# A change to a kernel

A Trainium2 kernel in raw Bass. Each change is traced through the code before it is run; then its result is given, and at the end why.

## The inputs

From the reference program:

~~~python
kernel_name = 'mk_gnn_preln_d2_gnn_r8_7c23f2'
~~~

The reference program's inputs, by name, type and shape:

~~~text
x: float32 [1250, 512]
src: int32 [20000]
dst: int32 [20000]
edge_attr_64: float32 [20000, 64]
L0_gnn_eps: float32 []
L0_gnn_W1: float32 [512, 1024]
L0_gnn_b1: float32 [1024]
L0_gnn_g1: float32 [1024]
L0_gnn_be1: float32 [1024]
L0_gnn_W2: float32 [1024, 512]
L0_gnn_b2: float32 [512]
L0_gnn_g2: float32 [512]
L0_gnn_be2: float32 [512]
L1_gnn_W1: float32 [1088, 512]
L1_gnn_b1: float32 [512]
L1_gnn_W2: float32 [512, 512]
L1_gnn_b2: float32 [512]
L1_gnn_W3: float32 [1024, 512]
L1_gnn_b3: float32 [512]
L1_gnn_W4: float32 [512, 512]
L1_gnn_b4: float32 [512]
L1_gnn_gamma: float32 [512]
L1_gnn_beta: float32 [512]
~~~

## The kernel

This version passes the check below. Parts that the changes do not touch are left out, as marked.

~~~python
from contextlib import ExitStack
import concourse.bass as bass
from concourse import mybir
ALU = mybir.AluOpType
ACT = mybir.ActivationFunctionType
F32 = mybir.dt.float32
F32R = mybir.dt.float32r
I32 = mybir.dt.int32
AX = mybir.AxisListType
P = 128
NODES, DIM, HID0, EDGE_DIM = 1250, 512, 1024, 64
EDGES = 20000
NT = -(-NODES // P)
NP = NT * P
KD = DIM // P
KH = HID0 // P
GROUP = 4
RING = 4
TILES = -(-EDGES // (GROUP * RING * P)) * GROUP * RING
GROUPS = TILES // GROUP
PAIRS = TILES // 2
R_LOW, R_EXTRA, R_NEXT, R_WRAP, R_WORDS = range(5)
R_USED = 3
PW = 2 * P
EDGE_PAIRS = -(-EDGES // PW)
LAST = (EDGE_PAIRS - 1) // 2
SLOTS = 4
BLOCKS = 4
BW = NP // BLOCKS
# ... lines 30 to 39 left out
def gnn_kernel(nc, x, src_cols, dst_cols, dst_rows, edge_attr_t, eps, cols, rows, w01, w02,
               w1, w2, w3, w4, out):
    ctx = ExitStack()
    with ctx:
        place = [nc.sbuf_base + (-nc.sbuf_base) % 64]
        def sb(name, shape, dt=F32, at=None):
            size = 4
            for n in shape[1:]:
                size *= n
            if at is None:
                at = place[0]
                place[0] += size + (-size) % 32
            return nc.alloc_sbuf_tensor_at(name, shape, dt, offset=at), at + size + (-size) % 32
        X, _ = sb("x_nodes", [P, NT, DIM])
        h_at = place[0]
        H, agg_at = sb("h_nodes", [P, NT, DIM])
        AGG, _ = sb("agg_nodes", [P, NT, DIM])
        t1_at = place[0]
        T1, _ = sb("act_t", [P, KD, NP])
        h1t_at = place[0]
        H1T, _ = sb("hidden_t", [P, KH, NP])
# ... lines 61 to 65 left out
        W2_HI, _ = sb("w2_hi", [P, KD, DIM], F32R)
        W2_LO, _ = sb("w2_lo", [P, KD, DIM], F32R)
        WE_HI, _ = sb("we_hi", [P, DIM], F32R)
        WE_LO, w2_end = sb("we_lo", [P, DIM], F32R)
        b2_at = place[0]
        B2_R, _ = sb("b2_parts", [P, DIM], F32R)
        ONES_R, _ = sb("ones", [P, P], F32R)
        ROWS, _ = sb("rows", [P, 5, DIM])
        IDENT, _ = sb("ident", [P, P])
# ... lines 75 to 85 stand in the diff
        XHOT_R, _ = sb("onehot_extra_r", [P, 2, P], F32R, at=xhot_at)
        COLS, _ = sb("cols", [P, NCOLS])
        STATS, _ = sb("stats", [P, NT, 6])
        BSTATS, _ = sb("bn_stats", [P, KH, 6 * BLOCKS])
        MV, _ = sb("bn_mean_var", [P, KH, 2])
        LN_MV, _ = sb("ln_mean_var", [P, NT, 2])
        NBIAS, _ = sb("ln_bias", [P, NT])
        RSTD, _ = sb("rstd", [P, NT])
        TMP, _ = sb("tmp", [P, 5, NT])
        SCALE, _ = sb("bn_scale", [P, KH])
        SHIFT, _ = sb("bn_shift", [P, KH])
        EPS1, _ = sb("eps1", [P, 1])
        CONST, _ = sb("consts", [P, 2])
        PLACE, _ = sb("partition", [P, 1])
        iota_at = place[0]
        IOTA, _ = sb("iota", [P, NP])
        W4, at = sb("w4", [P, KD, DIM], at=iota_at)
        XWORK_0, at = sb("mish3_work_0", [P, 2, BW], at=at)
        XWORK_1, _ = sb("mish3_work_1", [P, 2, BW], at=b2_at)
        XWORK = (XWORK_0[:, :, :], XWORK_1[:, :, :])
# ... lines 106 to 122 stand in the diff
        W01_LO, _ = sb("w01_lo", [P, KD, HID0], F32R, at=wa_at)
        W01_HI, at = sb("w01_hi", [P, KD, HID0], F32R, at=w2_at)
        assert at <= w2_end
        W02_LO, _ = sb("w02_lo", [P, KH, DIM], F32R, at=wb_at)
        W02_HI, at = sb("w02_hi", [P, KH, DIM], F32R, at=agg_at)
        assert at <= t1_at
        Z0_HI, _ = sb("z0_t_hi", [P, KD, NP], F32R, at=t1_at)
        Z0_LO, _ = sb("z0_t_lo", [P, KD, NP], F32R, at=h_at)
        H1_LO, _ = sb("hidden_lo", [P, KH, NP], F32R, at=h1t_at)
        H1_HIGHS = [sb(f"hidden_hi_{n}", [P, KH // 2, NP], F32R, at=at)[0] for n, at in enumerate((h_at, w2_at))]
# ... lines 133 to 135 left out
        HT_HI, _ = sb("h_t_hi", [P, KD, NP], F32R, at=t1_at)
        HT_LO, _ = sb("h_t_lo", [P, KD, NP], F32R, at=h1t_at + 4 * KD * NP)
        W1_LO, _ = sb("w1_lo", [P, 2 * KD, DIM], F32R, at=wa_at)
        W1_HI, _ = sb("w1_hi", [P, 2 * KD, DIM], F32R, at=wb_at)
        PST, _ = sb("p_stage", [P, NT, DIM], at=h1t_at)
        EA, at = sb("mish1_work", [P, KD, PW], at=t1_at)
        EB, at = sb("mish2_work", [P, 2, DIM], at=at)
        HF, at = sb("h_full", [P, KD, PW], at=at)
        MSG, at = sb("message", [P, 2, DIM], at=at)
        MSG_HI, at = sb("message_hi", [P, 2, DIM], F32R, at=at)
        assert at <= h1t_at
        GP, at = sb("gather_pq", [P, 2 * SLOTS, DIM], at=h1t_at)
        AT_RAW, at = sb("edge_attr", [P, 2, PW], at=at)
        AT_R, at = sb("edge_attr_parts", [P, 2, PW], F32R, at=at)
        assert at <= h1t_at + 4 * KD * NP
        H_HI, at = sb("h_hi", [P, 2, KD, PW], F32R, at=h1t_at + 4 * KD * NP)
        H_LO, at = sb("h_lo", [P, 2, KD, PW], F32R, at=at)
        MSG_LO, at = sb("message_lo", [P, 2, DIM], F32R, at=at)
        assert at <= h1t_at + 4 * KH * NP
        HN_HI, _ = sb("hn_t_hi", [P, KD, NP], F32R, at=t1_at)
        HN_LO, _ = sb("hn_t_lo", [P, KD, NP], F32R, at=h1t_at)
        AG_HI, _ = sb("agg_t_hi", [P, KD, NP], F32R, at=h1t_at + 4 * KD * NP)
        AG_LO, at = sb("agg_t_lo", [P, KD, NP], F32R, at=w2_at)
        assert at <= w2_end
        W3_HI, _ = sb("w3_hi", [P, 2 * KD, DIM], F32R, at=wa_at)
        W3_LO, _ = sb("w3_lo", [P, 2 * KD, DIM], F32R, at=wb_at)
        UT, _ = sb("u_t", [P, KD, NP], at=agg_at)
        BANKS = ctx.enter_context(nc.psum_tensor("banks", [P, 8, 512], F32))
        Z1, SEG, Z2 = BANKS[:, 0:2, :], BANKS[:, 2:4, :], BANKS[:, 4:8, :]
        TR = BANKS[:, 0:4, :]
        Z1v = Z1[:, :, :].rearrange("p b (c e) -> p (b c) e", c=2)
# ... lines 167 to 173 stand in the diff
        x_in = [sem(f"x_in{g}") for g in range(LG)]
        split_in, w1_in, w3_in, w4_in = (sem(n) for n in ("split_in", "w1_in", "w3_in", "w4_in"))
        range_out, range_in, ranges_in, range_ready = (sem(n) for n in
            ("range_out", "range_in", "ranges_in", "range_ready"))
        pool_const, dve_const, dve_chain = (sem(n) for n in ("pool_const", "dve_const", "dve_chain"))
        var_ready, std_ready, h_ready, h_stored = (sem(n) for n in
# ... lines 180 to 186 stand in the diff
        xhot_ready, xseg_done, xagg_done = sem("xhot_ready"), sem("xseg_done"), sem("xagg_done")
        tr_done = sem("tr_done")
        w3_hi, w3_lo, ag_hi, ag_lo, hn_hi, hn_lo = (sem(n) for n in
            ("w3_hi_made", "w3_lo_made", "ag_hi_made", "ag_lo_made", "hn_hi_made", "hn_lo_made"))
        mm_done, mm_moved = sem("mm_done"), sem("mm_moved")
        bn_ready, bn_applied = sem("bn_ready"), sem("bn_applied")
        w01_hi, w01_lo, w02_hi, w02_lo, w1_hi, w1_lo = (sem(n) for n in
            ("w01_hi_made", "w01_lo_made", "w02_hi_made", "w02_lo_made", "w1_hi_made", "w1_lo_made"))
        z0_hi, z0_lo, h1_hi, h1_lo, ht_hi, ht_lo = (sem(n) for n in
            ("z0_hi_made", "z0_lo_made", "h1_hi_made", "h1_lo_made", "ht_hi_made", "ht_lo_made"))
        q_moved, p_stored, q_stored = sem("q_moved"), sem("p_stored"), sem("q_stored")
        attr_in = [sem(f"attr_in{j}") for j in range(2)]
        attr_hi, attr_ready = sem("attr_hi"), sem("attr_ready")
        z1_done, a_exp, a_sq, a_ln, a_r, h_hi, h_lo = (sem(n) for n in
            ("z1_done", "a_exp", "a_sq", "a_ln", "a_r", "h_hi", "h_lo"))
        h_full = [sem(f"h_full_{h}") for h in range(2)]
        z2_done = sem("z2_done")
        b_exp, b_sq, b_ln, b_r, msg_full, msg_hi, msg_lo = (sem(n) for n in
            ("b_exp", "b_sq", "b_ln", "b_r", "msg_full", "msg_hi", "msg_lo"))
        u_bias, u_exp, u_cut, u_sq, u_ln, u_r, u_ready = (sem(n) for n in
            ("u_bias", "u_exp", "u_cut", "u_sq", "u_ln", "u_r", "u_ready"))
        y_done, y_moved, out_ready, out_stored = (sem(n) for n in
            ("y_done", "y_moved", "out_ready", "out_stored"))
        block = ctx.enter_context(nc.Block())
        def range_words(row, word, n):
            return RANGE[0:1, bass.ds(R_WORDS * row + word, n)]
        def live(s):
            return not isinstance(s, int) or 0 <= s < EDGE_PAIRS
        def after(s, first):
            return not isinstance(s, int) or s >= first
        TR_R2 = NT
        VAR_BN1 = LG
        VAR_BN2 = VAR_BN1 + KH
# ... lines 220 to 225 stand in the diff
        MM_2 = BLOCKS * KH
        MM_PQ = MM_2 + BLOCKS * KD
# ... lines 228 to 234 stand in the diff
            sp.dma_start(SRC[:, :], src_cols).then_inc(idx_in, 16)
# ... lines 236 to 245 stand in the diff
                sp.wait_ge(h_ready, b)
                sp.dma_start(h_tab[a * P:b * P, :].rearrange("(t p) d -> p t d", p=P), H[:, a:b, :]).then_inc(h_stored, 16)
            for c in range(KD):
                sp.wait_ge(agg_done, SUMS0 + RING + 2 * c)
                sp.dma_start(WA0[:, c, :], w01[c * P:(c + 1) * P, :]).then_inc(w01_in, 16)
            for c in range(KD):
                sp.wait_ge(agg_done, SUMS0 + RING + 2 * (KD + c))
                sp.dma_start(WB[:, 2 * c:2 * c + 2, :], w02[2 * c * P:2 * (c + 1) * P, :].rearrange("(k p) n -> p k n", p=P)).then_inc(w02_in, 16)
            sp.wait_ge(agg_done, SUMS0 + RING + 4 * KD)
            sp.dma_start(ROWS[:, :, :], rows.partition_broadcast(P)).then_inc(rows_in, 16)
# ... lines 256 to 261 left out
            for nt in range(NT):
                sp.wait_ge(mm_moved, FREE + MM_PQ + nt + 1)
                sp.dma_start(p_tab[nt * P:(nt + 1) * P, :], PST[:, nt, :]).then_inc(p_stored, 16)
# ... lines 265 to 275 left out
            with sp.Fori(1, 1 + 2 * KD) as i:
                attributes(i)
                sp.dma_start(WB[:, bass.ds(i - 1, 1), :].rearrange("p o n -> p (o n)"),
                             w3[bass.ds((i - 1) * P, P), :]).then_inc(w3_in, 16)
            with sp.Fori(1 + 2 * KD, EDGE_PAIRS // 2) as i:
                attributes(i)
            attributes(EDGE_PAIRS // 2, EDGE_PAIRS % 2)
# ... lines 283 to 290 left out
        def _(pool):
# ... lines 292 to 294 left out
            pool.wait_ge(pool_const, 2)
            nc.gpsimd.affine_select(out=IDENT[:, :], in_=IDENT[:, :], compare_op=ALU.not_equal, fill=1.0,
                                    base=0, pattern=[[-1, P]], channel_multiplier=1).then_inc(pool_const, 1)
# ... lines 298 to 327 stand in the diff
            pool.wait_ge(w02_hi, 1)
            nc.gpsimd.tensor_tensor(W02_LO[:, :, :], WB[:, :, :], W02_HI[:, :, :].bitcast(F32), ALU.subtract).then_inc(w02_lo, 1)
# ... lines 330 to 370 stand in the diff
                nc.gpsimd.tensor_copy(W3_HI[:, c, :], WB[:, c, :]).then_inc(w3_hi, 1)
                pool.wait_ge(w3_hi, n + 1)
                nc.gpsimd.tensor_tensor(W3_LO[:, c, :], WB[:, c, :], W3_HI[:, c, :].bitcast(F32), ALU.subtract).then_inc(w3_lo, 1)
        @block.tensor
        def _(pe):
            extras = pe.alloc_register("pe_extras")
            pe.reg_mov(extras, 1)
            more = pe.alloc_register("pe_more")
            def load_extra(row):
                pe.load(more, range_words(row, R_EXTRA, 1))
                return pe.snap(more, min_val=0, max_val=NT - 1)
            def segment_sum(bank, hots, rows):
                for j, (hot, row) in enumerate(zip(hots, rows)):
                    mm = pe.matmul(bank, hot, row, start=(j == 0), stop=(j == len(hots) - 1))
                return mm
            def extra_tiles(more_tiles, bank, hots, rows):
                with pe.If(more_tiles > 0):
                    with pe.Fori(0, more_tiles) as _:
                        n = pe.snap(extras)
                        pe.wait_ge(xagg_done, n)
                        pe.wait_ge(xhot_ready, n + 1)
                        segment_sum(bank, hots, rows).then_inc(xseg_done, 1)
                        pe.reg_add(extras, extras, 1)
            pe.wait_ge(range_in, 16)
            def rows0(g):
                return [ROWS0[:, g, j, :] for j in range(GROUP)]
            def segment0(i, g):
                n = RING * i + g
                pe.wait_ge(gat0[g], 16 * GROUP * (i + 1))
                pe.wait_ge(hot_ready, n + 1)
# ... lines 401 to 407 stand in the diff
            segment0(0, 0)
            with pe.Fori(0, GROUPS // RING - 1) as i:
                groups0(i, False)
            groups0(GROUPS // RING - 1, True)
            freed = []
            def transposes(source, ready, count, moved, base, back=False):
                for nt in range(NT):
                    n = len(freed)
                    pe.wait_ge(ready, count(nt))
                    if n >= 4:
                        pe.wait_ge(*freed[n - 4])
                    for c in range(KD):
                        view = source[:, c, nt * P:(nt + 1) * P] if back else source[:, nt, c * P:(c + 1) * P]
                        mm = pe.transpose(TR[:, n % 4, c * P:(c + 1) * P], view, IDENT[:, :])
                    mm.then_inc(tr_done, 1)
                    freed.append((moved, base + nt + 1))
            def product_t(base, weights, acts, kn, on, ready, count):
                def terms(k, o, b):
                    bank = Z2[:, bass.ds(b, 1), 0:BW].rearrange("p o n -> p (o n)")
                    nodes = bass.ds(b * BW, BW)
                    for n, (w, a) in enumerate(((0, 1), (1, 0), (0, 0))):
                        mm = pe.matmul(bank, weights[w][:, k, o * P:(o + 1) * P], acts[a](k)[:, nodes],
                                       start=(k == 0 and n == 0), stop=(k == kn - 1 and n == 2), skip_group_check=True)
                    return mm
                for k in range(kn):
                    pe.wait_ge(ready, count(k))
                    for b in range(BLOCKS):
                        if k == 0:
                            pe.wait_ge(mm_moved, base + b + 1)
                        mm = terms(k, 0, b)
                        if k == kn - 1:
                            mm.then_inc(mm_done, 1)
                for o in range(1, on):
                    with pe.Fori(0, BLOCKS) as b:
                        pe.wait_ge(mm_moved, base + BLOCKS * o + b + 1)
                        for k in range(kn):
                            mm = terms(k, o, b)
# ... lines 445 to 456 left out
            for part, moved, base in ((0, mm_moved, FREE + MM_PQ), (1, q_moved, 0)):
                for nt in range(NT):
# ... lines 459 to 461 left out
                    for k in range(KD):
                        for a, w in ((HT_LO, W1_HI), (HT_HI, W1_LO), (HT_HI, W1_HI)):
                            mm = pe.matmul(Z2[:, 2 * part + nt % 2, :], a[:, k, nt * P:(nt + 1) * P], w[:, KD * part + k, :],
# ... lines 465 to 468 left out
            def z1(s, slot, j, gathered):
                pe.wait_ge(gat1[slot], gathered)
                for b in range(2):
# ... lines 472 to 479 left out
                    for c in (2 * b, 2 * b + 1):
                        for w in (WE_HI, WE_LO):
                            mm = pe.matmul(Z1v[:, c, :], w[:, c * P:(c + 1) * P], AT_R[:, j, :],
                                           skip_group_check=True, start=False, stop=(w is WE_LO and c == 2 * b + 1))
                mm.then_inc(z1_done, 1)
            def z2(s, j, k):
                at, e = Z2[:, 2 * j + k, :], slice(k * P, (k + 1) * P)
# ... lines 487 to 495 left out
                    pe.wait_ge(h_lo, s + 1)
                for c in range(KD):
                    mm = pe.matmul(at, H_LO[:, j, c, e], W2_HI[:, c, :], start=False, stop=(c == KD - 1))
# ... lines 499 to 533 stand in the diff
            pe.wait_ge(hn_lo, NT)
            with pe.Fori(0, BLOCKS) as b:
                for o in range(KD):
                    pe.wait_ge(u_ready, UPAIRS * b + o // 2 + 1)
                    for k in range(2 * KD):
                        high, low = (HN_HI, HN_LO) if k < KD else (AG_HI, AG_LO)
                        for n, (w, a) in enumerate(((W3_HI, low), (W3_LO, high), (W3_HI, high))):
                            mm = pe.matmul(Z2[:, o, 0:BW], w[:, k, o * P:(o + 1) * P], a[:, k % KD, bass.ds(b * BW, BW)],
                                           start=(k == 0 and n == 0), stop=(k == 2 * KD - 1 and n == 2))
                    mm.then_inc(mm_done, 1)
            pe.wait_ge(w4_in, 16)
            for nt in range(NT):
# ... lines 546 to 548 left out
                for k in range(KD):
                    mm = pe.matmul(SEG[:, nt % 2, :], UT[:, k, nt * P:(nt + 1) * P], W4[:, k, :],
# ... lines 551 to 553 left out
        def _(act):
# ... lines 555 to 648 left out
            def edge_step(s, j, loaded):
                if live(s):
                    exp1(s)
                    sq1(s)
                    log1(s)
                if live(s - 2):
                    exp2(s - 2, j)
                if live(s):
                    inv1(s)
                if live(s - 2):
                    sq2(s - 2)
                    log2(s - 2)
                if live(s + 2):
                    attr_high(s + 2, j, loaded)
                if live(s - 2):
                    inv2(s - 2)
# ... lines 665 to 692 left out
        def _(dve):
            chain = [0]
            def link(ins):
                chain[0] += 1
                ins.then_inc(dve_chain, 1)
                dve.wait_ge(dve_chain, chain[0])
            extras = dve.alloc_register("dve_extras")
            dve.reg_mov(extras, 1)
            def ln_stats(source, g):
# ... lines 702 to 705 left out
                for nt in range(a, b):
                    dve.wait_ge(dve_chain, chain[0] - (b - 1 - nt))
                    ins = nc.vector.bn_aggr(LN_MV[:, nt, :], STATS[:, nt, :])
# ... lines 709 to 738 left out
            def load_range(n, row):
                dve.load(range_regs[n], range_words(row, R_LOW, R_USED))
            def low_tile(n):
                return dve.snap(range_regs[n][R_LOW], min_val=0, max_val=NT - 1)
            def make_hots(hots, rel, tile, past=0):
                for j, at in enumerate(hots):
                    ins = nc.vector.tensor_scalar(at, IOTA[:, bass.ds(past * P, P)], rel[:, bass.ds(tile + j, 1)], None, ALU.is_equal)
                return ins
            def node_tile(nt):
                return AGG[:, bass.ds(nt, 1), :].rearrange("p o d -> p (o d)")
            def add_sums(n, row, bank):
                next_tile = dve.snap(range_regs[n][R_NEXT], min_val=0, max_val=NT - 1)
                for nt, where in ((low_tile(n), FROM_LOW), (next_tile, BELOW_LOW)):
                    at = node_tile(nt)
                    ins = nc.vector.scalar_tensor_tensor(at, bank, where[:, bass.ds(row, 1)], at, ALU.mult, ALU.add)
                return ins
            def sums_extra(n, rel, tile, hots, bank, added):
                past = dve.snap(range_regs[n][R_EXTRA], min_val=0, max_val=NT - 1)
                with dve.If(past > 0):
                    low = low_tile(n)
                    with dve.Fori(0, past) as k:
                        dve.reg_mov(past_low, low + k + 1)
                        nt = dve.snap(past_low, min_val=0, max_val=NT - 1)
                        n_extra = dve.snap(extras)
                        dve.wait_ge(agg_done, added)
                        dve.wait_ge(xseg_done, n_extra)
                        dve.wait_ge(xagg_done, n_extra)
                        make_hots(hots, rel, tile, k + 1).then_inc(xhot_ready, 1)
                        dve.wait_ge(xseg_done, n_extra + 1)
                        nc.vector.tensor_tensor(node_tile(nt), node_tile(nt), bank, ALU.add).then_inc(xagg_done, 1)
                        dve.reg_add(extras, extras, 1)
            past_low = dve.alloc_register("dve_past_low")
            def wait_extras():
                extra = dve.snap(extras)
# ... lines 773 to 812 stand in the diff
                if g > 0:
                    ln_scale(g - 1, 0)
            ln_scale(LG - 1, 0)
            dve.wait_ge(idx_in, 32)
            dve.wait_ge(ranges_in, 16)
            nc.vector.tensor_copy(RANGES[:, :, :], RANGES_I[:, :, :]).then_inc(dve_chain, 1)
            chain[0] += 1
            link(nc.vector.tensor_copy(DSTF[:, :], DST[:, :]))
            dve.wait_ge(pool_const, 4)
# ... lines 822 to 851 stand in the diff
                    hots0(n + 2, (g + 2) % RING)
                sums_extra(g, REL_G, GROUP * n, [XHOT[:, j, :] for j in range(GROUP)], BANKS[:, XBANK, :], SUMS0 + n)
# ... lines 854 to 860 stand in the diff
            nc.vector.tensor_scalar(AGG[:, :, :], H[:, :, :], EPS1[:, 0:1], None, ALU.mult).then_inc(agg_done, 1)
            link(nc.vector.tensor_tensor(X[:, :, :], X[:, :, :], H[:, :, :], ALU.add))
            with dve.Fori(0, GROUPS // RING - 1) as i:
                for g in range(RING):
                    group0(RING * i + g, g, True)
            for g in range(RING):
                group0(GROUPS - RING + g, g, g < RING - 2)
                for c in range(g * KD // RING, (g + 1) * KD // RING):
                    dve.wait_ge(w01_hi, c + 1)
                    nc.vector.tensor_tensor(W01_LO[:, c, :], WA0[:, c, :], W01_HI[:, c, :].bitcast(F32), ALU.subtract).then_inc(w01_lo, 1)
            dve.wait_ge(h_stored, H_STORED)
            move_lo(Z0_LO, Z0_HI, 0, z0_hi, z0_lo)
            batch_norm(H1T, KH, CG1, CBE1, MM_1, VAR_BN1)
            for k in range(KH):
                dve.wait_ge(h1_hi, k + 1)
                nc.vector.tensor_tensor(H1_LO[:, k, :], H1T[:, k, :], hidden_hi(k).bitcast(F32), ALU.subtract).then_inc(h1_lo, 1)
# ... lines 877 to 901 left out
            def wide(row):
# ... lines 903 to 908 left out
            def attr_rest(s, j):
                dve.wait_ge(attr_hi, s + 1)
                low = AT_R[EDGE_DIM:P, j, :]
                nc.vector.tensor_tensor(low, AT_RAW[EDGE_DIM:P, j, :], low.bitcast(F32), ALU.subtract).then_inc(attr_ready, 1)
            def full1(s, h):
# ... lines 914 to 916 left out
                nc.vector.scalar_tensor_tensor(HF[:, 2 * h:2 * h + 2, :].rearrange("p c e -> p (c e)"),
                                               EA[:, 2 * h:2 * h + 2, :].rearrange("p c e -> p (c e)"),
                                               -0.5, Z1[:, h, :], ALU.add, ALU.mult).then_inc(h_full[h], 1)
# ... lines 920 to 924 left out
                nc.vector.tensor_copy(H_HI[:, j, :, :], HF[:, :, :]).then_inc(h_hi, 1)
            def lo1(s, j):
# ... lines 927 to 933 stand in the diff
                    dve.wait_ge(msg_lo, s)
                nc.vector.scalar_tensor_tensor(MSG[:, :, :].rearrange("p k d -> p (k d)"), EB[:, :, :].rearrange("p k d -> p (k d)"),
                                               -0.5, Z2[:, 2 * j:2 * j + 2, :].rearrange("p k d -> p (k d)"),
                                               ALU.add, ALU.mult).then_inc(msg_full, 1)
            def hi2(s):
                dve.wait_ge(msg_full, s + 1)
                dve.wait_ge(seg_done, GROUPS + s)
                nc.vector.tensor_copy(MSG_HI[:, :, :], MSG[:, :, :]).then_inc(msg_hi, 1)
# ... lines 942 to 959 stand in the diff
                if live(s - 2):
                    message(s - 2, j)
                if live(s + 2):
                    attr_rest(s + 2, j)
                if live(s - 2):
                    hots1(s - 2, j)
# ... lines 966 to 986 stand in the diff
            with dve.Fori(0, BLOCKS) as b:
                for q in range(UPAIRS):
                    n, work = UPAIRS * b + q, XWORK[q]
                    at = UT[:, 2 * q:2 * q + 2, bass.ds(b * BW, BW)]
# ... lines 991 to 994 left out
                    nc.vector.scalar_tensor_tensor(at, work, -0.5, at, ALU.add, ALU.mult).then_inc(u_ready, 1)
            def finish(g):
                a, b = LN_GROUPS[g]
                for nt in range(a, b):
                    dve.wait_ge(norm_done, nt + 1)
                    link(nc.vector.tensor_tensor(H[:, nt, :], H[:, nt, :], ROWS[:, ROW_GAMMA, :], ALU.mult))
                    nc.vector.tensor_tensor(H[:, nt, :], H[:, nt, :], X[:, nt, :], ALU.add).then_inc(out_ready, 1)
            for g, (a, b) in enumerate(LN_GROUPS):
# ... lines 1003 to 1012 left out
def kernel(**inputs):
# ... lines 1014 to 1021 left out
    dst = np.full(TILES * P, NP - 1, np.int32)
# ... lines 1023 to 1027 left out
    rows = ["L1_gnn_b1", "L1_gnn_b2", "L1_gnn_b4", "L1_gnn_gamma", "L1_gnn_beta"]
# ... lines 1029 to 1050 left out
~~~

## The check

Each version is built for the chip and then run in the instruction-level simulator with its race detector on. The run must end, and the outputs must be finite and agree with the reference within bounds. A version can fail by a data race, a semaphore race, a deadlock, NaN or inf, wrong values, a read of memory that it has not written, or a refusal by the build. The simulator fills memory that was never written with NaN and refuses most reads of bytes that still belong to an earlier tile.

## Change 1, to the kernel above

~~~diff
--- before.py
+++ after.py
@@ -75,11 +75,9 @@
         SRC, _ = sb("src", [P, TILES], I32)
         DST, _ = sb("dst", [P, TILES], I32)
         REL_G, _ = sb("dst_in_group", [P, TILES])
-        REL_P, _ = sb("dst_in_pair", [P, TILES])
-        FROM_LOW, _ = sb("from_low", [P, PAIRS + GROUPS])
-        BELOW_LOW, _ = sb("below_low", [P, PAIRS + GROUPS])
-        RANGE, _ = sb("tile_range", [1, R_WORDS * (PAIRS + GROUPS)], I32)
-        IDX, _ = sb("gather_index", [P, RING, 4], I32)
+        FROM_LOW, _ = sb("from_low", [P, GROUPS])
+        BELOW_LOW, _ = sb("below_low", [P, GROUPS])
+        RANGE, _ = sb("tile_range", [1, R_WORDS * GROUPS], I32)
         ONEHOT, _ = sb("onehot", [P, 2, 2, P], F32R)
         xhot_at = place[0]
         XHOT, _ = sb("onehot_extra", [P, GROUP, P])
@@ -106,17 +104,14 @@
         assert max(place[0], at) <= nc.sbuf_usable_end
         ROWS0, at = sb("gather_h", [P, RING, GROUP, DIM], at=t1_at)
         HOT0, at = sb("onehot_0", [P, RING, GROUP, P], at=at)
-        DST_P, at = sb("dst_pairs", [PAIRS, 2 * P], I32, at=at)
         DST_G, at = sb("dst_groups", [GROUPS, GROUP * P], I32, at=at)
-        RNG_P, at = sb("range_pairs", [PAIRS, R_WORDS], I32, at=at)
         RNG_G, at = sb("range_groups", [GROUPS, R_WORDS], I32, at=at)
-        LOHI, at = sb("lowest_highest", [P, 2, 2], I32, at=at)
-        MULTI, at = sb("past_window", [P, 2, 1], I32, at=at)
-        RANGES_I, at = sb("ranges_int", [P, PAIRS + GROUPS, R_WORDS], I32, at=at)
-        RANGES, at = sb("ranges", [P, PAIRS + GROUPS, R_WORDS], at=at)
-        WINDOW, at = sb("in_window", [P, PAIRS + GROUPS], at=at)
+        LOHI, at = sb("lowest_highest", [GROUPS, 2], I32, at=at)
+        MULTI, at = sb("past_window", [GROUPS, 1], I32, at=at)
+        RANGES_I, at = sb("ranges_int", [P, GROUPS, R_WORDS], I32, at=at)
+        RANGES, at = sb("ranges", [P, GROUPS, R_WORDS], at=at)
+        WINDOW, at = sb("in_window", [P, GROUPS], at=at)
         DSTF, at = sb("dst_f", [P, TILES], at=at)
-        NEXT_P, at = sb("in_next_p", [P, TILES], at=at)
         NEXT_G, at = sb("in_next_g", [P, TILES], at=at)
         assert at <= h1t_at + 4 * KH * NP
         W2_RAW, WE_RAW = AGG[:, 0:KD, :], AGG[:, KD, :]
@@ -167,7 +162,7 @@
         h_tab = nc.dram_tensor("h_table", [NP, DIM], F32)
         p_tab = nc.dram_tensor("p_table", [NP, DIM], F32)
         q_tab = nc.dram_tensor("q_table", [NP, DIM], F32)
-        r_tab = nc.dram_tensor("range_table", [PAIRS + GROUPS, R_WORDS], I32)
+        r_tab = nc.dram_tensor("range_table", [GROUPS, R_WORDS], I32)
         def sem(name):
             return ctx.enter_context(nc.semaphore(name))
         idx_in, small_in, w01_in, w02_in = (sem(n) for n in ("idx_in", "small_in", "w01_in", "w02_in"))
@@ -180,7 +175,6 @@
             ("var_ready", "std_ready", "h_ready", "h_stored"))
         norm_done, scale_ready, drow_in, r2_moved, rows_in = (sem(n) for n in
             ("norm_done", "scale_ready", "drow_in", "r2_moved", "rows_in"))
-        idx_copied = sem("idx_copied")
         gat0 = [sem(f"gathered0_{g}") for g in range(RING)]
         gat1 = [sem(f"gathered1_{j}") for j in range(SLOTS)]
         hot_ready, seg_done, agg_done = sem("hot_ready"), sem("seg_done"), sem("agg_done")
@@ -220,6 +214,7 @@
         VAR_LN2 = VAR_BN2 + KD
         VAR_LN3 = VAR_LN2 + LG
         SUMS0, SUMS1 = 1, GROUPS + 2
+        EDGE_GROUPS = -(-EDGE_PAIRS // 2)
         XBANK = 4
         MM_1 = 0
         FREE = 4
@@ -228,7 +223,6 @@
         H_STORED, TABLE_STORED = 16 * LG, 16 * NT
         @block.sync
         def _(sp):
-            sp.dma_start(DST_P[:, :], dst_rows.rearrange("(s t) e -> s (t e)", t=2)).then_inc(drow_in, 16)
             sp.dma_start(DST_G[:, :], dst_rows.rearrange("(g t) e -> g (t e)", t=GROUP)).then_inc(drow_in, 16)
             for g, (a, b) in enumerate(LN_GROUPS):
                 sp.dma_start(X[:, a:b, :], x[a * P:b * P, :].rearrange("(t p) d -> p t d", p=P)).then_inc(x_in[g], 16)
@@ -236,10 +230,9 @@
             sp.dma_start(DST[:, :], dst_cols).then_inc(idx_in, 16)
             sp.dma_start(COLS[:, :], cols).then_inc(small_in, 16)
             sp.dma_start(EPS1[:, :], eps.partition_broadcast(P)).then_inc(small_in, 16)
-            sp.wait_ge(range_ready, 2)
-            sp.dma_start(r_tab[0:PAIRS, :], RNG_P[:, :]).then_inc(range_out, 16)
-            sp.dma_start(r_tab[PAIRS:, :], RNG_G[:, :]).then_inc(range_out, 16)
-            sp.wait_ge(range_out, 32)
+            sp.wait_ge(range_ready, 1)
+            sp.dma_start(r_tab[:, :], RNG_G[:, :]).then_inc(range_out, 16)
+            sp.wait_ge(range_out, 16)
             sp.dma_start(RANGE[0:1, :], r_tab.rearrange("(o s) j -> o (s j)", o=1)).then_inc(range_in, 16)
             sp.dma_start(RANGES_I[:, :, :], r_tab[:, :].partition_broadcast(P)).then_inc(ranges_in, 16)
             for a, b in LN_GROUPS:
@@ -298,30 +291,16 @@
             nc.gpsimd.iota(PLACE[:, :], [[0, 1]], base=0, channel_multiplier=1,
                            allow_small_or_imprecise_dtypes=True).then_inc(pool_const, 1)
             pool.wait_ge(idx_in, 32)
-            held = [pool.alloc_register(f"pool_held{n}") for n in range(2)]
-            def reached(n, value):
-                if isinstance(value, int):
-                    return value
-                pool.reg_mov(held[n], value)
-                return pool.snap(held[n])
             pool.wait_ge(h_stored, H_STORED)
-            def gather0(i, first):
-                for g in range(RING):
-                    n = RING * i + g
-                    summed, copied = reached(0, SUMS0 + n - RING + 1), reached(1, n + 1)
-                    pool.wait_ge(idx_in, 32)
-                    if not first:
-                        pool.wait_ge(agg_done, summed)
-                    nc.gpsimd.tensor_copy(IDX[:, g, :], SRC[:, bass.ds(GROUP * n, GROUP)]).then_inc(idx_copied, 1)
-                    pool.wait_ge(h_stored, H_STORED)
-                    pool.wait_ge(idx_copied, copied)
-                    for j in range(GROUP):
-                        nc.gpsimd.indirect_dma_start(
-                            ROWS0[:, g, j, :], None, h_tab[:, :],
-                            bass.IndirectOffsetOnAxis(ap=IDX[:, g, j:j + 1], axis=0)).then_inc(gat0[g], 16)
-            gather0(0, True)
-            with pool.Fori(1, GROUPS // RING) as i:
-                gather0(i, False)
+            for n in range(GROUPS):
+                g = n % RING
+                if n >= RING:
+                    pool.wait_ge(agg_done, SUMS0 + n - RING + 1)
+                for j in range(GROUP):
+                    t = GROUP * n + j
+                    nc.gpsimd.indirect_dma_start(
+                        ROWS0[:, g, j, :], None, h_tab[:, :],
+                        bass.IndirectOffsetOnAxis(ap=SRC[:, t:t + 1], axis=0)).then_inc(gat0[g], 16)
             pool.wait_ge(w02_in, 16 * KD)
             pool.wait_ge(tr_done, NT)
             nc.gpsimd.tensor_copy(W02_HI[:, :, :], WB[:, :, :]).then_inc(w02_hi, 1)
@@ -330,41 +309,32 @@
             pool.wait_ge(w1_hi, 1)
             nc.gpsimd.tensor_tensor(W1_LO[:, :, :], WA[:, :, :], W1_HI[:, :, :].bitcast(F32), ALU.subtract).then_inc(w1_lo, 1)
             pool.wait_ge(agg_done, SUMS0 + GROUPS)
-            def gather_p(i, j):
-                s = SLOTS * i + j
-                in_psum, copied = reached(0, s - SLOTS + 1), reached(1, GROUPS + 2 * (s + 1))
-                pool.wait_ge(idx_in, 32)
-                if not isinstance(s, int) or s >= SLOTS:
-                    pool.wait_ge(z1_done, in_psum)
-                nc.gpsimd.tensor_copy(IDX[:, j, 0:2], SRC[:, bass.ds(2 * s, 2)]).then_inc(idx_copied, 1)
-                nc.gpsimd.tensor_copy(IDX[:, j, 2:4], DST[:, bass.ds(2 * s, 2)]).then_inc(idx_copied, 1)
-                pool.wait_ge(p_stored, TABLE_STORED)
-                pool.wait_ge(idx_copied, copied)
+            def gather_p(s):
+                j = s % SLOTS
+                if s >= SLOTS:
+                    pool.wait_ge(z1_done, s - SLOTS + 1)
                 for k in range(2):
                     nc.gpsimd.indirect_dma_start(
                         GP[:, 2 * j + k, :], None, p_tab[:, :],
-                        bass.IndirectOffsetOnAxis(ap=IDX[:, j, k:k + 1], axis=0)).then_inc(gat1[j], 16)
-            def gather_q(i, j):
-                p_rows = reached(0, 64 * i + 32)
-                pool.wait_ge(q_stored, TABLE_STORED)
-                pool.wait_ge(gat1[j], p_rows)
+                        bass.IndirectOffsetOnAxis(ap=SRC[:, 2 * s + k:2 * s + k + 1], axis=0)).then_inc(gat1[j], 16)
+            def gather_q(s):
+                j = s % SLOTS
+                pool.wait_ge(gat1[j], 64 * (s // SLOTS) + 32)
                 for k in range(2):
                     nc.gpsimd.indirect_dma_start(
                         GP[:, 2 * j + k, :], None, q_tab[:, :],
-                        bass.IndirectOffsetOnAxis(ap=IDX[:, j, 2 + k:3 + k], axis=0),
+                        bass.IndirectOffsetOnAxis(ap=DST[:, 2 * s + k:2 * s + k + 1], axis=0),
                         compute_op=ALU.add).then_inc(gat1[j], 16)
-            for j in range(SLOTS):
-                gather_p(0, j)
-            for j in range(SLOTS - 1):
-                gather_q(0, j)
-            def gathers(i, slots):
-                for j in range(slots):
-                    gather_p(i, j)
-                    gather_q(i - (j == 0), (j - 1) % SLOTS)
-            with pool.Fori(1, EDGE_PAIRS // SLOTS) as i:
-                gathers(i, SLOTS)
-            gathers(EDGE_PAIRS // SLOTS, EDGE_PAIRS % SLOTS)
-            gather_q((EDGE_PAIRS - 1) // SLOTS, (EDGE_PAIRS - 1) % SLOTS)
+            pool.wait_ge(p_stored, TABLE_STORED)
+            for s in range(SLOTS):
+                gather_p(s)
+            pool.wait_ge(q_stored, TABLE_STORED)
+            for s in range(SLOTS - 1):
+                gather_q(s)
+            for s in range(SLOTS, EDGE_PAIRS):
+                gather_p(s)
+                gather_q(s - 1)
+            gather_q(EDGE_PAIRS - 1)
             for n in range(KD):
                 c = slice(2 * n, 2 * n + 2)
                 pool.wait_ge(w3_in, 16 * 2 * KD)
@@ -401,7 +371,7 @@
                 segment_sum(BANKS[:, g, :], [HOT0[:, g, j, :] for j in range(GROUP)], rows0(g)).then_inc(seg_done, 1)
             def groups0(i, last):
                 for g in range(RING):
-                    more_tiles = load_extra(PAIRS + RING * i + g)
+                    more_tiles = load_extra(RING * i + g)
                     if not last or g < RING - 1:
                         segment0(i + (g + 1) // RING, (g + 1) % RING)
                     extra_tiles(more_tiles, BANKS[:, XBANK, :], [XHOT[:, j, :] for j in range(GROUP)], rows0(g))
@@ -499,35 +469,37 @@
                 if k == 1:
                     mm.then_inc(z2_done, 1)
             MSG_ROWS = [m[:, k, :] for k in range(2) for m in (MSG_HI, MSG_LO)]
-            def segment1(s, j):
+            def segment1(s, j, last):
                 pe.wait_ge(msg_lo, s + 1)
-                segment_sum(SEG[:, 0, :], [ONEHOT[:, j, k, :] for k in range(2) for _ in range(2)], MSG_ROWS).then_inc(seg_done, 1)
+                for n, row in enumerate(MSG_ROWS):
+                    mm = pe.matmul(SEG[:, 0, :], ONEHOT[:, j, n // 2, :], row, start=(j == 0 and n == 0), stop=(last and n == 3))
+                mm.then_inc(seg_done, 1)
             def extras1(more_tiles):
                 extra_tiles(more_tiles, SEG[:, 1, :], [XHOT_R[:, k, :] for k in range(2) for _ in range(2)], MSG_ROWS)
-            def edge_step(s, slot, gathered):
+            def edge_step(s, slot, gathered, group):
                 j = slot % 2
                 if live(s - 4):
-                    more_tiles = load_extra(s - 4)
+                    more_tiles = load_extra(group)
                 if live(s):
                     z1(s, slot, j, gathered)
                 if live(s - 2):
                     z2(s - 2, j, 1)
                 if live(s - 4):
-                    segment1(s - 4, j)
+                    segment1(s - 4, j, j == 1 or isinstance(s, int) and s - 4 == EDGE_PAIRS - 1)
                 if live(s - 1):
                     z2(s - 1, 1 - j, 0)
                 if live(s - 4):
                     extras1(more_tiles)
             for s in range(SLOTS):
-                edge_step(s, s, 64)
+                edge_step(s, s, 64, None)
             with pe.Fori(1, EDGE_PAIRS // SLOTS) as i:
                 for j in range(SLOTS):
-                    edge_step(SLOTS * i + j, j, 64 * (i + 1))
+                    edge_step(SLOTS * i + j, j, 64 * (i + 1), 2 * i + (j - 4) // 2)
             for s in range(EDGE_PAIRS - EDGE_PAIRS % SLOTS, EDGE_PAIRS + 4):
-                edge_step(s, s % SLOTS, 64 * (s // SLOTS + 1))
+                edge_step(s, s % SLOTS, 64 * (s // SLOTS + 1), (s - 4) // 2)
             extra_sums = pe.snap(extras)
             pe.wait_ge(xagg_done, extra_sums)
-            transposes(AGG, agg_done, lambda nt: SUMS1 + EDGE_PAIRS, ag_lo, 0)
+            transposes(AGG, agg_done, lambda nt: SUMS1 + EDGE_GROUPS, ag_lo, 0)
             transposes(H, h_ready, lambda nt: 2 * NT, hn_lo, 0)
             pe.wait_ge(w3_lo, KD)
             pe.wait_ge(ag_lo, NT)
@@ -773,40 +745,35 @@
                 dve.wait_ge(xagg_done, extra)
             nc.vector.memset(B2_R[:, :].bitcast(F32), 0.0).then_inc(dve_chain, 1)
             nc.vector.memset(ONES_R[:, :].bitcast(F32), 1.0).then_inc(dve_chain, 1)
-            chain[0] += 3
+            chain[0] += 2
             for n, (start, count) in enumerate(((mm_moved, FREE), (u_ready, UPAIRS),
                                                 (xhot_ready, 1), (xseg_done, 1), (xagg_done, 1))):
                 nc.vector.memset(TMP[:, 0, n:n + 1], 0.0).then_inc(start, count)
             nc.vector.memset(CONST[:, 1:2], LN_EPS).then_inc(dve_const, 1)
-            nc.vector.memset(RNG_P[:, :], 0).then_inc(dve_chain, 1)
             link(nc.vector.memset(RNG_G[:, :], 0))
-            dve.wait_ge(drow_in, 32)
-            tables = [(rng, LOHI[0:n, t, :], MULTI[0:n, t, :]) for t, (rng, n) in enumerate(((RNG_P, PAIRS), (RNG_G, GROUPS)))]
+            dve.wait_ge(drow_in, 16)
             def for_tables(step):
-                for n, (rng, lohi, multi) in enumerate(tables):
-                    for ins in step(rng, lohi, multi):
-                        ins.then_inc(dve_chain, 1)
-                        chain[0] += 1
+                for ins in step(RNG_G, LOHI, MULTI):
+                    ins.then_inc(dve_chain, 1)
+                    chain[0] += 1
                 dve.wait_ge(dve_chain, chain[0])
-            for (rng, lohi, multi), dst in zip(tables, (DST_P, DST_G)):
-                nc.vector.tensor_reduce(lohi[:, 0:1], dst[:, :], AX.X, ALU.min).then_inc(dve_chain, 1)
-                nc.vector.tensor_reduce(lohi[:, 1:2], dst[:, :], AX.X, ALU.max).then_inc(dve_chain, 1)
-                chain[0] += 2
-            dve.wait_ge(dve_chain, chain[0])
+            for_tables(lambda rng, lohi, multi: (
+                nc.vector.tensor_reduce(lohi[:, 0:1], DST_G[:, :], AX.X, ALU.min),
+                nc.vector.tensor_reduce(lohi[:, 1:2], DST_G[:, :], AX.X, ALU.max)))
             tile_bits = P.bit_length() - 1
             for_tables(lambda rng, lohi, multi: (
-                nc.vector.tensor_scalar(rng[:, R_LOW:R_LOW + 2], lohi, tile_bits, None, ALU.arith_shift_right),
+                nc.vector.tensor_scalar(rng[:, R_LOW:R_LOW + 2], lohi[:, :], tile_bits, None, ALU.arith_shift_right),
                 nc.vector.tensor_scalar(rng[:, R_WRAP:R_WRAP + 1], lohi[:, 0:1], P - 1, None, ALU.bitwise_and),
-                nc.vector.tensor_tensor(multi, lohi[:, 1:2], lohi[:, 0:1], ALU.subtract)))
+                nc.vector.tensor_tensor(multi[:, :], lohi[:, 1:2], lohi[:, 0:1], ALU.subtract)))
             for_tables(lambda rng, lohi, multi: (
-                nc.vector.tensor_scalar(multi, multi, P, None, ALU.is_ge),
+                nc.vector.tensor_scalar(multi[:, :], multi[:, :], P, None, ALU.is_ge),
                 nc.vector.tensor_tensor(rng[:, R_EXTRA:R_EXTRA + 1], rng[:, R_EXTRA:R_EXTRA + 1], rng[:, R_LOW:R_LOW + 1], ALU.subtract),
                 nc.vector.tensor_scalar(lohi[:, 0:1], rng[:, R_LOW:R_LOW + 1], NT - 1, -2, ALU.is_equal, ALU.mult)))
             for_tables(lambda rng, lohi, multi: (
                 nc.vector.scalar_tensor_tensor(rng[:, R_NEXT:R_NEXT + 1], rng[:, R_LOW:R_LOW + 1], 1, lohi[:, 0:1], ALU.add, ALU.add),
-                nc.vector.tensor_tensor(rng[:, R_EXTRA:R_EXTRA + 1], rng[:, R_EXTRA:R_EXTRA + 1], multi, ALU.mult),
-                nc.vector.scalar_tensor_tensor(rng[:, R_WRAP:R_WRAP + 1], multi, 0, rng[:, R_WRAP:R_WRAP + 1], ALU.is_equal, ALU.mult)))
-            nc.vector.memset(TMP[:, 0, 0:1], 0.0).then_inc(range_ready, 2)
+                nc.vector.tensor_tensor(rng[:, R_EXTRA:R_EXTRA + 1], rng[:, R_EXTRA:R_EXTRA + 1], multi[:, :], ALU.mult),
+                nc.vector.scalar_tensor_tensor(rng[:, R_WRAP:R_WRAP + 1], multi[:, :], 0, rng[:, R_WRAP:R_WRAP + 1], ALU.is_equal, ALU.mult)))
+            nc.vector.memset(TMP[:, 0, 0:1], 0.0).then_inc(range_ready, 1)
             for g in range(LG):
                 dve.wait_ge(x_in[g], 16)
                 ln_stats(X, g)
@@ -822,30 +789,22 @@
             for at, word, value, op in ((FROM_LOW, R_WRAP, PLACE[:, 0:1], ALU.is_le), (BELOW_LOW, R_WRAP, PLACE[:, 0:1], ALU.is_gt),
                                         (WINDOW, R_EXTRA, 0.0, ALU.is_equal)):
                 nc.vector.tensor_scalar(at[:, :], RANGES[:, :, word], value, None, op).then_inc(dve_chain, 1)
-            views = []
-            for rel, nxt, first, n in ((REL_P, NEXT_P, 0, PAIRS), (REL_G, NEXT_G, PAIRS, GROUPS)):
-                wide = [P, n, TILES // n]
-                rel, nxt, dst = (a[:, :].rearrange("p (n t) -> p n t", n=n) for a in (rel, nxt, DSTF))
-                rows = slice(first, first + n)
-                views.append((rel, nxt, WINDOW[:, rows].rearrange("p (n o) -> p n o", o=1).broadcast_to(wide)))
-                nc.vector.scalar_tensor_tensor(rel, RANGES[:, rows, R_LOW:R_LOW + 1].broadcast_to(wide), -float(P), dst,
-                                               ALU.mult, ALU.add).then_inc(dve_chain, 1)
-            chain[0] += 5
+            wide_g = [P, GROUPS, GROUP]
+            rel, dst = (a[:, :].rearrange("p (n t) -> p n t", n=GROUPS) for a in (REL_G, DSTF))
+            nxt = NEXT_G[:, :].rearrange("p (n t) -> p n t", n=GROUPS)
+            window = WINDOW[:, :].rearrange("p (n o) -> p n o", o=1).broadcast_to(wide_g)
+            nc.vector.scalar_tensor_tensor(rel, RANGES[:, :, R_LOW:R_LOW + 1].broadcast_to(wide_g), -float(P), dst,
+                                           ALU.mult, ALU.add).then_inc(dve_chain, 1)
+            chain[0] += 4
             dve.wait_ge(dve_chain, chain[0])
-            for rel, nxt, window in views:
-                nc.vector.scalar_tensor_tensor(nxt, rel, float(P), window, ALU.is_ge, ALU.mult).then_inc(dve_chain, 1)
-            chain[0] += 2
-            dve.wait_ge(dve_chain, chain[0])
-            for rel, nxt, window in views:
-                nc.vector.scalar_tensor_tensor(rel, nxt, -float(P), rel, ALU.mult, ALU.add).then_inc(dve_chain, 1)
-            chain[0] += 2
-            dve.wait_ge(dve_chain, chain[0])
+            link(nc.vector.scalar_tensor_tensor(nxt, rel, float(P), window, ALU.is_ge, ALU.mult))
+            link(nc.vector.scalar_tensor_tensor(rel, nxt, -float(P), rel, ALU.mult, ALU.add))
             dve.wait_ge(small_in, 32)
             link(nc.vector.tensor_scalar(EPS1[:, :], EPS1[:, :], 1.0, None, ALU.add))
             dve.wait_ge(pool_const, 3)
             dve.wait_ge(range_in, 16)
             def hots0(n, g):
-                load_range(g, PAIRS + n)
+                load_range(g, n)
                 make_hots([HOT0[:, g, j, :] for j in range(GROUP)], REL_G, GROUP * n).then_inc(hot_ready, 1)
             def group0(n, g, ahead):
                 if ahead:
@@ -854,7 +813,7 @@
                 wait_extras()
                 dve.wait_ge(seg_done, n + 1)
                 dve.wait_ge(agg_done, SUMS0 + n)
-                add_sums(g, PAIRS + n, BANKS[:, g, :]).then_inc(agg_done, 1)
+                add_sums(g, n, BANKS[:, g, :]).then_inc(agg_done, 1)
             for g in range(2):
                 hots0(g, g)
             dve.wait_ge(h_ready, NT)
@@ -927,7 +886,7 @@
                 dve.wait_ge(h_hi, s + 1)
                 nc.vector.tensor_tensor(H_LO[:, j, :, :], HF[:, :, :], H_HI[:, j, :, :].bitcast(F32), ALU.subtract).then_inc(h_lo, 1)
             def hots1(s, j):
-                make_hots([ONEHOT[:, j, k, :] for k in range(2)], REL_P, 2 * s).then_inc(hot_ready, 1)
+                make_hots([ONEHOT[:, j, k, :] for k in range(2)], REL_G, 2 * s).then_inc(hot_ready, 1)
             def message(s, j):
                 dve.wait_ge(b_r, s + 1)
                 if after(s, 1):
@@ -942,18 +901,22 @@
             def lo2(s):
                 dve.wait_ge(msg_hi, s + 1)
                 nc.vector.tensor_tensor(MSG_LO[:, :, :], MSG[:, :, :], MSG_HI[:, :, :].bitcast(F32), ALU.subtract).then_inc(msg_lo, 1)
-            def sums1(s, n):
-                wait_extras()
-                dve.wait_ge(seg_done, GROUPS + s + 1)
-                dve.wait_ge(agg_done, SUMS1 + s)
-                add_sums(n, s, SEG[:, 0, :]).then_inc(agg_done, 1)
-                sums_extra(n, REL_P, 2 * s, [XHOT_R[:, k, :] for k in range(2)], SEG[:, 1, :], SUMS1 + s + 1)
-            def edge_step(s, j):
-                if live(s - 2):
-                    load_range(j, s - 2)
+            def sums1(s, group, last):
+                if last:
+                    wait_extras()
+                    dve.wait_ge(agg_done, SUMS1 + group)
+                    dve.wait_ge(seg_done, GROUPS + s + 1)
+                    add_sums(0, group, SEG[:, 0, :]).then_inc(agg_done, 1)
+                    sums_extra(0, REL_G, 2 * s, [XHOT_R[:, k, :] for k in range(2)], SEG[:, 1, :], SUMS1 + group + 1)
+                else:
+                    sums_extra(0, REL_G, 2 * s, [XHOT_R[:, k, :] for k in range(2)], SEG[:, 1, :], SUMS1 + group)
+            def edge_step(s, j, i):
                 if live(s):
                     for h in range(2):
                         full1(s, h)
+                if live(s - 3):
+                    hi2(s - 3)
+                if live(s):
                     hi1(s, j)
                 if live(s - 3):
                     lo2(s - 3)
@@ -966,21 +929,21 @@
                 if live(s):
                     lo1(s, j)
                 if live(s - 3):
-                    sums1(s - 3, 1 - j)
-                if live(s - 2):
-                    hi2(s - 2)
+                    sums1(s - 3, i - 2 + j, j == 0 or isinstance(s, int) and s - 3 == EDGE_PAIRS - 1)
+                if live(s - 2) and j == 0:
+                    load_range(0, i - 1)
             for j in range(2):
                 attr_rest(j, j)
             dve.wait_ge(q_stored, TABLE_STORED)
             nc.vector.memset(AGG[:, :, :], 0.0).then_inc(agg_done, 1)
             for s in range(4):
-                edge_step(s, s % 2)
+                edge_step(s, s % 2, s // 2)
             with dve.Fori(2, LAST - 1) as i:
                 for j in range(2):
-                    edge_step(2 * i + j, j)
+                    edge_step(2 * i + j, j, i)
             for s in range(2 * (LAST - 1), EDGE_PAIRS + 3):
-                edge_step(s, s % 2)
-            dve.wait_ge(agg_done, SUMS1 + EDGE_PAIRS)
+                edge_step(s, s % 2, s // 2)
+            dve.wait_ge(agg_done, SUMS1 + EDGE_GROUPS)
             move_lo(AG_LO, AG_HI, 3 * NT, ag_hi, ag_lo, scale=-2.0)
             move_lo(HN_LO, HN_HI, 4 * NT, hn_hi, hn_lo)
             link(nc.vector.tensor_tensor(H[:, :, :], H[:, :, :], wide(ROW_B4), ALU.add))
~~~

### Trace

1. Hunks in order.
   - SBUF tables: REL_P and IDX go; FROM_LOW, BELOW_LOW and RANGE shrink to GROUPS rows.
   - Scratch: the pair tables go; LOHI is [GROUPS,2] and MULTI [GROUPS,1].
   - r_tab has GROUPS rows. `idx_copied` goes. EDGE_GROUPS is new.
   - SP: one DST_G load, `range_ready` 1, `range_out` 16.
   - Pool: gathers unrolled in Python, offsets taken straight from SRC and DST.
   - PE: `load_extra(RING * i + g)`; segment1 accumulates two pairs in SEG bank 0; edge_step gets `group`; the transposes wait for SUMS1 + EDGE_GROUPS.
   - DVE: one table set-up, REL_G in hots1, add_sums in sums1 once per group, hi2 moved one step later, load_range moved.

2. Constants. TILES = 160, GROUPS = 40, PAIRS = 80, EDGE_PAIRS = 79, LAST = 39, EDGE_GROUPS = 40, SUMS0 = 1, SUMS1 = 42. SBUF use only falls, so no space question arises.

3. Do the set-up counts agree? B2_R and ONES_R add 2 and `link` on RNG_G makes 3, matching `chain[0] += 2`. `drow_in` gets one 16 and DVE waits 16. `range_ready` rises by 1 and SP waits 1; the store gives 16 and SP waits 16. The three FROM_LOW/BELOW_LOW/WINDOW instructions plus rel make 4, matching `chain[0] += 4`; the next two use `link`. No wait is over- or under-counted.

4. Are the new operands legal? lohi, multi and RNG_G all have 40 partitions, and every handle is indexed (`multi[:, :]`). `RANGES[:, :, R_LOW:R_LOW+1]` is [128,40,1], broadcast to [128,40,4]; REL_G viewed as (40,4) is 160 columns. r_tab flattened is 200 words, the size of RANGE. No printed line still uses REL_P, NEXT_P, RNG_P, IDX or `reached`.

5. Pool, phase 0. Who writes SRC before it becomes offsets? SP's two index loads, and `pool.wait_ge(idx_in, 32)` precedes; nothing printed rewrites SRC or DST. The removed copies carried only the IDX waits. Group n = 4 waits for agg_done 1+4-4+1 = 2, which is add_sums(0); group 39 waits for 37, which is add_sums(35). Could extras still be reading ROWS0? In group0, sums_extra stands before add_sums, and its loop waits for xseg_done, so the count also covers the extras.

6. Pool, phase 1. `p_stored` and `q_stored` are waited once, before the first p gather and the first q gather. gather_p(4) waits for z1_done 1; gather_q(3) waits for gat1[3] 32; s = 78, j = 2, waits for 64*19+32 = 1248. Could other increments meet that 32? The next p gather on a slot needs z1 of s-4, which itself waited for the full 64, so no other DMA is then in flight on that semaphore. The issue order p(s), q(s-1) gives PE every z1 it needs.

7. PE group numbers. In the loop i = 1, j = 0: s = 4, pair 0, group 2-2 = 0. j = 1 gives (1-4)//2 = -2, group 0; j = 2 gives group 1. i = 18, j = 3: s = 75, pair 71, group 36-1 = 35. Tail s = 82: pair 78, group 39. Starts fall at j = 0; stops at j = 1 or pair 78. Pair 78 has j = 0, so it starts and stops alone.

8. Does anything clear bank 2 between a group's two pairs? Z1 uses banks 0-1, Z2 banks 4-7, extras bank 3. By the Trainium skill's PSUM page, first_mm clears bits only in its own bank and quadrants, so the sum survives. Every open group closes inside one loop body (pairs 0,1 and 2,3). Other matmuls interleave without `skip_group_check`; they target different banks with static addresses, and nothing printed opens a second group in bank 2.

9. DVE trips.
   - s = 2 (i = 1): load_range(0,0).
   - s = 3: sums1(0, group 0, not last), extras only, agg_done ≥ 42, given by the AGG memset (1+40+1).
   - s = 4: sums1(1, 0, last) waits for seg_done 42, adds, agg_done 43; then load_range(0,1).
   - Middle, i = 20: s = 40 does pair 37, group 18, last; s = 41 does pair 38, group 19, first.
   - Tail s = 80: pair 77, group 38, last; load_range(0,39). s = 81: pair 78, group 40-2+1 = 39, last by the int test.
   
   The total is 42+40 = 82, which the PE transposes and DVE both await.

10. Do PE and DVE agree on extras? Both visit extras per pair with the group's R_EXTRA, and DVE reloads its registers only after the last pair. Plain sums need REL_G with group masks: hots1 takes REL_G columns 2s, 2s+1, and add_sums takes row `group`. Phase 0 builds the same window over the same four tiles.

11. Could PE overwrite bank 2 before add_sums has read it? segment1(2) waits for msg_lo 3. lo2(2) is in DVE step 5; add_sums for group 0 is in step 4. The Trainium skill states that the Vector queue is strict FIFO, though its warning denies that this alone makes a same-engine read-after-write safe. Here the hazard is a read before another engine's write, and the increment comes from a later Vector instruction. lo2(2) also waits for msg_hi 3, from hi2(2), itself issued after add_sums, so two later Vector instructions stand between.

12. Moved hi2. In step s, hi2(s-3) waits for msg_full s-2 (message in step s-1) and seg_done 40+s-3, which is segment1(s-4). Extras on the old MSG_HI finished in sums1(s-4), step s-1, through xseg_done. hots1(s-2) then rewrites ONEHOT[j], last read by segment1(s-4), covered by that same seg_done. message(s-2) waits for msg_lo s-2, given by lo2(s-3) before it.

13. Deadlock? hi2(s-3) needs PE step s up to segment1(s-4): z1(s) needs step s-1's full1, z2(s-2) needs lo1(s-2), segment1 needs lo2(s-4) from step s-1; all earlier. The last sums1(s-3) needs segment1(s-3) in PE step s+1, which needs full1(s), lo1(s-1) and lo2(s-3), all issued earlier in DVE's order. Extras in PE step s+1 follow z2(s), which needs lo1(s), also before sums1. No cycle forms.

14. AGG updates: the non-last sums_extra waits for agg_done 42+group, so the preceding add is complete; the last one runs wait_extras first. Extras after add_sums wait for SUMS1 + group + 1. The final transposes also wait for xagg_done.

15. SP's lines 283-290 and most of ACT are left out; whether one waits on a high agg_done cannot be read. SP's printed agg_done waits use SUMS0 counts.

16. Weighing. No printed line fails. The riskiest access is reuse of SEG bank 0 across groups, closed by `pe.wait_ge(msg_lo, s + 1)` with lo2 behind add_sums. The remaining doubt is a hidden wait on the smaller agg_done total or the check's view of the open group. The forecast is a pass.

Verdict before the run: it passes the check (chance of passing: 79 in 100).

### Result

The version passed the check. It also gave the right result on a Trainium2 chip.

## Why change 1 passed

A near version deadlocked:

~~~text
DeadlockException: Deadlock detected!
simulate(): machine quiescent with 17 timeline(s) still parked — deadlock:
  core 0 I-146: parked on SemWait { wait: SyncWait { sync_type: semaphore, id: 115, ant_name: Some("range_ready"), wait_mode: sem_ge_imm, wait_value: Some(1), wait_reg: None }, receive_overhead_ns: 0 }
  core 0 I-1975: parked on SemWait { wait: SyncWait { sync_type: semaphore, id: 113, ant_name: Some("range_in"), wait_mode: sem_ge_imm, wait_value: Some(16), wait_reg: None }, receive_overhead_ns: 12 }
[cut]
~~~

From that version to this one:

~~~diff
--- before.py
+++ after.py
@@ -746,5 +746,5 @@
             nc.vector.memset(B2_R[:, :].bitcast(F32), 0.0).then_inc(dve_chain, 1)
             nc.vector.memset(ONES_R[:, :].bitcast(F32), 1.0).then_inc(dve_chain, 1)
-            chain[0] += 3
+            chain[0] += 2
             for n, (start, count) in enumerate(((mm_moved, FREE), (u_ready, UPAIRS),
                                                 (xhot_ready, 1), (xseg_done, 1), (xagg_done, 1))):
~~~

The riskiest count is the hand-kept `dve_chain` total at the start of the Vector stream. The change removes the `RNG_P` memset, which incremented `dve_chain`, so `chain[0] += 3` must become `chain[0] += 2`. Then B2_R and ONES_R give 2, `link(nc.vector.memset(RNG_G[:, :], 0))` gives a third, and `link` waits for 3.

The near version kept 3. `link` then waits for 4 while only three increments have been issued, and every further increment of `dve_chain` printed lies behind that wait on the same queue. The rule is the code's own: `dve.wait_ge(dve_chain, chain[0])` can pass only if `chain[0]` counts issued increments.

The message fits. The `range_ready` increment stands after the blocked `link`, so a wait for `range_ready` 1 parks, as SP's `sp.wait_ge(range_ready, 1)` would. SP's later load of RANGE never starts, so a wait for `range_in` 16 parks too. The printed part of the message does not show the `dve_chain` wait, but the code and the one-line difference between the two versions make it the first blocked wait. The kernel before the change had three such increments before `link`, matching its 3.

The version also gave the right result on the chip; no chip run of the near version is shown.

The trace in hindsight. Step 3 decided it: "B2_R and ONES_R add 2 and `link` on RNG_G makes 3" is the count the near version got wrong.

Step 8 has a false phrase: "Other matmuls interleave without `skip_group_check`". The printed z1 matmuls into `Z1v` carry `skip_group_check=True`; the printed `H_LO` matmul and `segment_sum` do not. The bank argument stands.

Step 13 leans on left-out waits of z1 and on the left-out condition of z2's printed `pe.wait_ge(h_lo, s + 1)`, and step 15 leaves ACT and some SP lines unread. The pass settles for this program the open doubts of step 16: no hidden wait blocked on the smaller agg_done total, and the check accepted the group held open across two pairs.

To carry over. When an edit removes an instruction that increments a semaphore whose expected value is counted by hand in the builder code, recount the increments issued before the next wait against that counter.
